# A change to a kernel

A Trainium2 kernel in Tile. Each change is traced through the code before it is run; then its result is given, and at the end why.

## The inputs

From the reference program:

~~~python
kernel_name = 'mk_seq_postln_d1_jaxref_r4_a7640d'
_drawn_inputs = setup_inputs
def setup_inputs(seed: int=0):
    np.random.seed(seed)
    _w = jnp.asarray
    def _L0_attn_setup():
        import jax, jax.numpy as jnp
        import numpy as np
        B, S, D, H = (2, 512, 512, 16)
        HD = D // H
        key = jax.random.key(seed)
        kx, kq, kk, kv, ko = jax.random.split(key, 5)
        scale = 1.0 / np.sqrt(D)
        return {'x': jax.random.normal(kx, (B, S, D), dtype=jnp.float32), 'wq': jax.random.normal(kq, (D, D), dtype=jnp.float32) * scale, 'wk': jax.random.normal(kk, (D, D), dtype=jnp.float32) * scale, 'wv': jax.random.normal(kv, (D, D), dtype=jnp.float32) * scale, 'wo': jax.random.normal(ko, (D, D), dtype=jnp.float32) * scale}
    _L0_attn_in = _L0_attn_setup()
    def _L0_ffn_setup():
        import jax, jax.numpy as jnp
        import numpy as np
        RANK = 64
        SCALING = 1.0 / RANK
        TEMPERATURE = 1.0
        key = jax.random.key(seed)
        k_x, k_a, k_b, k_w = jax.random.split(key, 4)
        B_, S, D = (4, 512, 512)
        E, R, O = (8, RANK, 512)
        x = jax.random.normal(k_x, (B_, S, D), dtype=jnp.float32)
        A = jax.random.normal(k_a, (E, R, D), dtype=jnp.float32) * (1.0 / np.sqrt(D))
        Bw = jax.random.normal(k_b, (E, O, R), dtype=jnp.float32) * 0.02
        Wr = jax.random.normal(k_w, (E, D), dtype=jnp.float32) * (1.0 / np.sqrt(D))
        br = jnp.zeros((E,), dtype=jnp.float32)
        return {'x': x, 'A': A, 'B': Bw, 'Wr': Wr, 'br': br}
    _L0_ffn_in = _L0_ffn_setup()
    _d = {'L0_attn_x': _L0_attn_in['x'], 'L0_attn_wq': _L0_attn_in['wq'], 'L0_attn_wk': _L0_attn_in['wk'], 'L0_attn_wv': _L0_attn_in['wv'], 'L0_attn_wo': _L0_attn_in['wo'], 'L0_ffn_A': _L0_ffn_in['A'], 'L0_ffn_B': _L0_ffn_in['B'], 'L0_ffn_Wr': _L0_ffn_in['Wr'], 'L0_ffn_br': _L0_ffn_in['br']}
    _x0 = _d['L0_attn_x']
    _d['L0_attn_x'] = jax.random.normal(jax.random.fold_in(jax.random.key(seed), 1), (4, 1024, 512), dtype=_x0.dtype)
    del _x0
    return _d
def setup_inputs(seed=0):
    import zlib
    import numpy as np
    out = dict(_drawn_inputs(seed))
    spreads = {'L0_ffn_br': (0.0, 0.8)}
    factors = {'L0_ffn_A': 8.0, 'L0_ffn_B': 8.0, 'L0_ffn_Wr': 8.0}
    for name, (base, spread) in spreads.items():
        noise = np.random.default_rng([zlib.crc32(name.encode()), seed]).standard_normal(out[name].shape)
        drawn = base * np.exp(spread * noise) if base else spread * noise
        out[name] = jnp.asarray(drawn.astype(out[name].dtype))
    for name, factor in factors.items():
        out[name] = (out[name] * factor).astype(out[name].dtype)
    return out
~~~

## The kernel

This version passes the check below. Parts that the changes do not touch are left out, as marked.

~~~python
from contextlib import ExitStack
import concourse.bass as bass
import concourse.tile as tile
from concourse import mybir
from concourse.bass import ts
from concourse.masks import make_identity
from concourse._compat import with_exitstack
F32 = mybir.dt.float32
BF16 = mybir.dt.bfloat16
I32 = mybir.dt.int32
U32 = mybir.dt.uint32
AF = mybir.ActivationFunctionType
ALU = mybir.AluOpType
AX = mybir.AxisListType
PSUM = bass.MemoryType.PSUM
P = 128
HD = 32
GH = P // HD
QC = 256
NP = 3
EPS = 1e-5
def keep_order(tc):
    last = {}
    for i in list(tc.nc.cur_bb.bb.instructions):
        if i.engine in last:
            tc.add_manual_dep(
# ... lines 27 to 29 left out
                reason="program order",
            )
        last[i.engine] = i
@with_exitstack
def attention_then_experts(
    ctx: ExitStack,
    tc: tile.TileContext,
    x: bass.AP,
    xt: bass.AP,
    wq: bass.AP,
    wk: bass.AP,
    wv: bass.AP,
# ... lines 42 to 47 stand in the diff
    rank: int,
):
    nc = tc.nc
    pe, act, dve, pool, sync = nc.tensor, nc.scalar, nc.vector, nc.gpsimd, nc.sync
    B, S, D = x.shape
    E = wr.shape[1]
    C = D // P
    NK = S // P
# ... lines 56 to 68 stand in the diff
    dram = ctx.enter_context(tc.tile_pool(name="dram", bufs=1, space=bass.MemoryType.DRAM))
    psum = ctx.enter_context(tc.tile_pool(name="psum", bufs=1, space=PSUM))
    banks = [psum.tile([P, 512], F32, tag=f"bank{i}", name=f"bank{i}") for i in range(8)]
    turn_of = [0]
    def bank():
        turn_of[0] += 1
# ... lines 75 to 81 stand in the diff
        return t
    wq_sb, load_wq = weight("wq", wq)
    wk_sb, load_wk = weight("wk", wk)
# ... lines 85 to 92 stand in the diff
    pool.tensor_copy(ident_b, ident)
    ones_b = const.tile([P, P], BF16, tag="ones_b", name="ones_b")
    pool.memset(ones_b, 1.0)
    ones = const.tile([P, HD], F32, tag="ones", name="ones")
    pool.memset(ones, 1.0)
    power = const.tile([P, TQ], F32, tag="power", name="power")
    pool.memset(power, -0.5)
    rev = const.tile([P, NT, E], F32, tag="rev", name="rev")
    for e in range(E):
        pool.memset(rev[:, :, e], float(E - e))
    before_f = work.tile([P, P], F32, tag="both", name="before_f")
    pool.memset(before_f, 1.0)
    pool.affine_select(
        out=before_f,
        in_=before_f,
        compare_op=ALU.is_gt,
        fill=0.0,
        base=0,
        pattern=[[1, P]],
        channel_multiplier=-1,
    )
    before = const.tile([P, P], BF16, tag="before", name="before")
    pool.tensor_copy(before, before_f)
    upto = const.tile([P, E, E], F32, tag="upto", name="upto")
    pool.memset(upto, 0.0)
    for e in range(E):
        pool.memset(upto[:, e, : e + 1], 1.0)
    full = const.tile([P, NT], F32, tag="full", name="full")
    for m in range(NT):
        pool.memset(full[:, m : m + 1], float(P * m))
    order = const.tile([P, NX], F32, tag="order", name="order")
    for j in range(NX):
# ... lines 125 to 210 stand in the diff
            r = slice(j * HD, j * HD + NP)
# ... lines 212 to 218 stand in the diff
        for k in range(2):
# ... lines 220 to 231 stand in the diff
        if kp == 0:
            dens[u, c] = work.tile([P, GH * QC], F32, tag="dens", name="dens")
            pool.tensor_add(
                dens[u, c],
# ... lines 236 to 266 stand in the diff
        var = work.tile([P, TQ], F32, tag="var", name="var")
        pool.tensor_scalar_add(var, mv[:, :, 1], EPS)
        rstd = work.tile([P, TQ], F32, tag="rstd", name="rstd")
        pool.tensor_tensor(rstd, var, power, ALU.pow)
        return rstd
    def stats(mv, i, h):
# ... lines 273 to 307 stand in the diff
                ps = bank()
                for c in range(C):
                    pe.transpose(ps[:, ts(c, P)], self.h[TQ * n + i][:, ts(c, P)], ident)
                act.copy(self.hT[:, i], ps.rearrange("p (c q) -> p c q", q=P))
        def logits(self, n):
            if n == 0:
                self.lg = work.tile([P, NT, E], F32, tag="lg", name="lg", bufs=1)
            ps = bank()[:, : TQ * E].rearrange("p (t e) -> p t e", e=E)
            for i in range(TQ):
                for c in range(C):
                    pe.matmul(ps[:, i, :], self.hT[:, i, c, :], wr_sb[:, c, :], start=(c == 0), stop=(c == C - 1))
            dve.tensor_add(self.lg[:, ts(n, TQ), :], ps, br_sb.unsqueeze(1).to_broadcast((P, TQ, E)))
        def weigh_experts(self):
            best = work.tile([P, NT], F32, tag="best", name="best")
            dve.tensor_reduce(best, self.lg, axis=AX.X, op=ALU.max)
            dve.tensor_sub(self.lg, self.lg, best.unsqueeze(2).to_broadcast((P, NT, E)))
            self.ex = work.tile([P, NT, E], F32, tag="ex", name="ex", bufs=1)
            act.activation(self.ex, self.lg, AF.Exp)
        def choose(self):
            every = (P, NT, E)
            pick = work.tile([P, NT, E], F32, tag="pick", name="pick", bufs=1)
            dve.tensor_scalar(pick, self.lg, 0.0, None, ALU.is_equal)
            dve.tensor_mul(pick, pick, rev)
            first = work.tile([P, NT], F32, tag="first", name="first")
            dve.tensor_reduce(first, pick, axis=AX.X, op=ALU.max)
            self.one = work.tile([P, NT + 1, E], BF16, tag="one", name="one", bufs=1)
            dve.tensor_tensor(self.one[:, :NT], pick, first.unsqueeze(2).to_broadcast(every), ALU.is_equal)
            pool.memset(self.one[:, NT], 0.0)
            den = work.tile([P, NT], F32, tag="den", name="den")
            dve.tensor_reduce(den, self.ex, axis=AX.X, op=ALU.add)
            gate = work.tile([P, NT], F32, tag="gate", name="gate")
# ... lines 339 to 354 left out
        def seat(self):
# ... lines 356 to 366 left out
            tiles = work.tile([P, E], F32, tag="tiles", name="tiles")
            dve.tensor_reduce(tiles, wide[:, :E], axis=AX.X, op=ALU.add)
            dve.tensor_mul(wide[:, :E], tiles.unsqueeze(1).to_broadcast((P, E, E)), upto)
            end = work.tile([P, E], F32, tag="end", name="end")
            dve.tensor_reduce(end, wide[:, :E], axis=AX.X, op=ALU.add)
            base = work.tile([P, E], F32, tag="base", name="base")
# ... lines 373 to 376 left out
            slot = work.tile([P, NT], F32, tag="slot", name="slot")
            dve.tensor_reduce(slot, some, axis=AX.X, op=ALU.add)
            self.slot = work.tile([P, NT], U32, tag="slot_i", name="slot_i")
            dve.tensor_copy(self.slot, slot)
            dve.tensor_tensor(
                wide,
                end.unsqueeze(1).to_broadcast((P, NX, E)),
                order.unsqueeze(2).to_broadcast((P, NX, E)),
                ALU.is_le,
            )
            whose = work.tile([P, NX], F32, tag="whose", name="whose")
            dve.tensor_reduce(whose, wide, axis=AX.X, op=ALU.add)
# ... lines 389 to 406 stand in the diff
                self.expert[j] = sync.value_load(self.whose[0:1, j : j + 1], min_val=0, max_val=E - 1)
                self.wa[k, i] = work.tile([P, C, R], F32, tag="wa", name="wa", bufs=4)
                sync.dma_start(self.wa[k, i], wa[bass.ds(self.expert[j], 1)].rearrange("e p c r -> (e p) c r"))
        def load_down(self, k):
            self.wb[k] = work.tile([P, D], F32, tag="wb", name="wb", bufs=2)
            for i in range(2):
                sync.dma_start(
                    self.wb[k][ts(i, R), :],
                    wb[bass.ds(self.expert[2 * k + i], 1)].rearrange("e r d -> (e r) d"),
                )
        def turn_tokens(self, k):
            self.xT[k] = work.tile([P, TQ, C, P], F32, tag="hT", name="xsT")
# ... lines 419 to 423 left out
        def up(self, k):
            ps = bank()
            for c in range(C):
                for i in range(2):
                    pe.matmul(
                        ps[ts(i, R), :P], self.wa[k, i][:, c, :], self.xT[k][:, i, c, :], start=(c == 0), stop=(c == C - 1)
                    )
            self.u[k] = work.tile([P, P], F32, tag="u", name="u")
            act.copy(self.u[k], ps[:, :P])
        def down(self, k):
            tiles = [bank() for _ in range(2)]
            for i, ps in enumerate(tiles):
                pe.matmul(ps, self.u[k][ts(i, R), :], self.wb[k][ts(i, R), :], start=True, stop=True)
            mv = self.y_mv[k] = work.tile([P, TQ, 2], F32, tag="y_mv", name="y_mv")
            for i, ps in enumerate(tiles):
# ... lines 439 to 449 stand in the diff
                    in_=t[:, :D],
                    in_offset=None,
                    bounds_check=B * S - 1,
                    oob_is_err=False,
                )
        def step(self, x):
            if 0 <= x - 1 < NT:
                self.up(x - 1)
            if 0 <= x - 2 < NT:
# ... lines 459 to 583 stand in the diff
):
    import numpy as np
    import concourse.bacc as bacc
    from concourse.bass_utils import run_bass_kernel_spmd
    x, A, Bw, br = (np.asarray(a) for a in (L0_attn_x, L0_ffn_A, L0_ffn_B, L0_ffn_br))
    E, R, D = A.shape
    layouts = {
        "x": x,
        "xt": x.transpose(0, 2, 1),
        "wq": np.asarray(L0_attn_wq).T,
        "wk": np.asarray(L0_attn_wk).T,
        "wv": np.asarray(L0_attn_wv).T,
# ... lines 596 to 601 stand in the diff
    nc = bacc.Bacc("TRN2", target_bir_lowering=False, num_devices=1)
    arrays, args = {}, []
    for name, a in layouts.items():
        a = np.ascontiguousarray(a)
        arrays[f"in_{name}"] = a
        args.append(nc.dram_tensor(f"in_{name}", a.shape, mybir.dt.from_np(a.dtype), kind="ExternalInput").ap())
    args.append(nc.dram_tensor("out_0", x.shape, F32, kind="ExternalOutput").ap())
    with tile.TileContext(nc) as tc:
        attention_then_experts(tc, *args, R)
    r = run_bass_kernel_spmd(nc, [arrays], core_ids=[0])
    return r.results[0]["out_0"]
~~~

## The check

Each version is built for the chip and then run in the instruction-level simulator with its race detector on. The run must end, and the outputs must be finite and agree with the reference within bounds. A version can fail by a data race, a semaphore race, a deadlock, NaN or inf, wrong values, a read of memory that it has not written, or a refusal by the build. The simulator fills memory that was never written with NaN and refuses most reads of bytes that still belong to an earlier tile. Tile gives a tile its slot at its first write; tiles of one tag take their slots in the order in which the code first writes them, while other ready work may be reordered; a deadlock over slots is found when the kernel is built. The race detector takes semaphore waits and drains, with what follows from them, as order. Queue order serves between TensorE's matmuls and transposes, except in the row-tile case below; on another engine it does not order a compute instruction's write after an earlier compute instruction's read, whatever the distance. It also counts as data races, when nothing orders them, two engines on one PSUM bank and 32-partition quadrant, reads included; two matmuls from different row tiles of one tiling mode into one bank and quadrant; and two Pool instructions in which different Q7 cores both read or both write the same 16 partitions, the cores being counted from each operand's start partition. A wait on an engine's compute instruction covers its earlier compute instructions. Most reads of SBUF or PSUM bytes last written under another tensor's name are refused, padding included.

## Change 1, to the kernel above

~~~diff
--- before.py
+++ after.py
@@ -42,6 +42,7 @@
     wo: bass.AP,
     wa: bass.AP,
     wb: bass.AP,
+    wu: bass.AP,
     wr: bass.AP,
     br: bass.AP,
     out: bass.AP,
@@ -56,13 +57,16 @@
     NQ = S // QC
     TQ = QC // P
     NS = 2 * NK
+    KP = NK // 2
     HT = NK // 2
+    TS = 2 * HT
+    H2 = D // 2
     R = rank
     NT = S // P
     NX = 2 * NT
     W = D + 2
     NOWHERE = 1 << 20
-    assert P == 2 * R and NT + E - 1 <= NX and NS == NQ * NK // 2
+    assert P == 2 * R and NT + E - 1 <= NX and NS == NQ * KP == 2 * TS and E * R == D
     scaling = 1.0 / rank
     const = ctx.enter_context(tc.tile_pool(name="const", bufs=1))
     work = ctx.enter_context(tc.tile_pool(name="work", bufs=2))
@@ -75,7 +79,8 @@
         return banks[(turn_of[0] - 1) % len(banks)]
     def weight(name, src):
         w = const.tile([P, C, src.shape[1]], F32, tag=name, name=name)
-        return w, lambda eng: eng.dma_start(w, src.rearrange("(c p) o -> p c o", p=P))
+        rows = src.rearrange("(c p) o -> p c o", p=P)
+        return w, lambda eng, cols: eng.dma_start(w[:, :, cols], rows[:, :, cols])
     def load_xt(b, n):
         t = work.tile([P, C, QC], F32, tag="xT", name="xT", bufs=3)
         sync.dma_start(t, xt[b].rearrange("(c p) s -> p c s", p=P)[:, :, ts(n, QC)])
@@ -85,8 +90,13 @@
     wv_sb, load_wv = weight("wv", wv)
     wo_sb, load_wo = weight("wo", wo)
     wr_sb, load_wr = weight("wr", wr)
-    load_wq(sync)
-    load_wk(act)
+    load_wq(sync, slice(0, P))
+    load_wk(act, slice(0, P))
+    first_xt = [load_xt(0, n) for n in range(2)]
+    load_wv(act, slice(0, H2))
+    load_wq(sync, slice(P, D))
+    load_wk(act, slice(P, D))
+    load_wv(act, slice(H2, D))
     ident = const.tile([P, P], F32, tag="ident", name="ident")
     make_identity(nc, ident)
     ident_b = const.tile([P, P], BF16, tag="ident_b", name="ident_b")
@@ -125,86 +135,103 @@
         pool.memset(order[:, j : j + 1], float(j))
     place_of = const.tile([P, B * NT], I32, tag="place_of", name="place_of")
     pool.iota(place_of, pattern=[[P, B * NT]], base=0, channel_multiplier=1)
-    nothing = work.tile([P, W], F32, tag="h", name="nothing", bufs=NT)
+    nothing = const.tile([P, W], F32, tag="nothing", name="nothing")
     pool.memset(nothing, 0.0)
     pool.memset(nothing[:, D + 1 :].bitcast(I32), NOWHERE)
-    sorted_x = [dram.tile([NX * P, W], F32, tag=f"sorted{b}", name=f"sorted{b}") for b in range(B)]
+    sorted_x = [dram.tile([NX * P, W], F32, tag=f"sorted{b}", name=f"sorted{b}") for b in range(B - 1)]
     spread_m = [const.tile([P, HT, GH, HD], BF16, tag=f"sm{i}", name=f"sm{i}") for i in range(2)]
     for t in spread_m:
         pool.memset(t, 0.0)
-    load_wv(nc.gpsimd)
-    load_wo(nc.gpsimd)
-    load_wr(nc.gpsimd)
+    expand_f = work.tile([E, E, R], F32, tag="dens", name="expand_f")
+    pool.memset(expand_f, 0.0)
+    pool.affine_select(
+        out=expand_f,
+        in_=expand_f,
+        compare_op=ALU.not_equal,
+        fill=1.0,
+        base=0,
+        pattern=[[-1, E], [0, R]],
+        channel_multiplier=1,
+    )
+    expand = const.tile([E, E * R], BF16, tag="expand", name="expand")
+    pool.tensor_copy(expand, expand_f.rearrange("e i r -> e (i r)"))
+    load_wo(nc.gpsimd, slice(0, D))
+    load_wr(nc.gpsimd, slice(0, E))
     br_sb = const.tile([P, E], F32, tag="br", name="br_sb")
     nc.gpsimd.dma_start(br_sb, br.to_broadcast((P, E)))
     def split(n, parts, name):
         pool.tensor_copy(parts[0], n)
         r = n
         for i in range(1, NP):
-            rest = work.tile(list(n.shape), F32, tag=name, name=name, bufs=4)
+            rest = work.tile(list(n.shape), F32, tag=name, name=name, bufs=2)
             pool.tensor_tensor(rest, r, parts[i - 1], ALU.subtract)
             pool.tensor_copy(parts[i], rest)
             r = rest
     units = [(b, g) for b in range(B) for g in range(C)]
-    qk, vS, mT, aT, top, probs, dens = {}, {}, {}, {}, {}, {}, {}
-    def project_qk(u, n):
-        b, g = units[u]
-        s = {}
-        def load():
-            s["x"] = load_xt(b, n)
-        def run():
-            if n == 0:
-                qk[u] = work.tile([P, 2, S], F32, tag="qk", name="qk", bufs=3)
-            ps = bank()
-            for i, w in enumerate((wq_sb, wk_sb)):
-                for c in range(C):
-                    pe.matmul(
-                        ps[:, ts(i, QC)], w[:, c, ts(g, P)], s["x"][:, c, :], start=(c == 0), stop=(c == C - 1)
-                    )
-            act.copy(qk[u][:, :, ts(n, QC)], ps.rearrange("p (i q) -> p i q", q=QC))
-        return load, run
-    def project_v(b, n):
-        s = {}
-        def load():
-            s["x"] = load_xt(b, n)
-        def row(t):
-            def f():
-                if n == 0 and t == 0:
-                    vS[b] = [work.tile([P, NK, D // 2], F32, tag="v", name="v", bufs=3) for _ in range(2)]
-                ps = bank()
-                for c in range(C):
-                    pe.matmul(ps, s["x"][:, c, ts(t, P)], wv_sb[:, c, :], start=(c == 0), stop=(c == C - 1))
-                for i in range(2):
-                    act.copy(vS[b][i][:, n * TQ + t, :], ps[:, ts(i, D // 2)])
-            return f
-        return [(load if t == 0 else None, row(t)) for t in range(TQ)]
-    def scores(u, s):
-        t, n = divmod(s, 2)
-        if s == 0:
-            top[u] = work.tile([P, NK, GH, 2], F32, tag="top", name="top")
+    U = len(units)
+    LAST = U - C
+    maxima = [(u, t, n) for u in range(LAST) for t in range(NK) for n in range(2)]
+    maxima += [(LAST + g, TQ * c + t, n) for c in range(NQ) for g in range(C) for t in range(TQ) for n in range(2)]
+    weights = [(u, c, kp) for u in range(LAST) for c in range(NQ) for kp in range(KP)]
+    weights += [(LAST + g, c, kp) for c in range(NQ) for g in range(C) for kp in range(KP)]
+    qT, kT, vS, mT, aT, top, probs, dens = {}, {}, {}, {}, {}, {}, {}, {}
+    class Load:
+        def __init__(self, b, n):
+            self.b, self.n, self.x = b, n, None
+        def __call__(self):
+            self.x = load_xt(self.b, self.n)
+    def project_q(u, x):
+        ps = bank()[:, :QC]
+        for c in range(C):
+            pe.matmul(ps, wq_sb[:, c, ts(units[u][1], P)], x.x[:, c, :], start=(c == 0), stop=(c == C - 1))
+        qT[u, x.n] = work.tile([P, QC], F32, tag="q", name="q", bufs=3 * NQ)
+        act.copy(qT[u, x.n], ps)
+    def project_k(u, x):
+        if x.n == 0:
+            kT[u] = work.tile([P, S], F32, tag="k", name="k", bufs=5)
+        ps = bank()[:, :QC]
+        for c in range(C):
+            pe.matmul(ps, wk_sb[:, c, ts(units[u][1], P)], x.x[:, c, :], start=(c == 0), stop=(c == C - 1))
+        act.copy(kT[u][:, ts(x.n, QC)], ps)
+    def project_v(h, x, t):
+        if x.n == 0 and t == 0:
+            vS[x.b, h] = work.tile([P, NK, H2], F32, tag="v", name="v", bufs=3)
+        ps = bank()[:, :H2]
+        for c in range(C):
+            pe.matmul(ps, x.x[:, c, ts(t, P)], wv_sb[:, c, ts(h, H2)], start=(c == 0), stop=(c == C - 1))
+        act.copy(vS[x.b, h][:, x.n * TQ + t, :], ps)
+    def scores(s):
+        u, t, n = maxima[s]
+        i, here = divmod(s, TS)
+        if here == 0:
+            top[i] = work.tile([P, HT, GH, 2], F32, tag="top", name="top")
         tiles = [bank() for _ in range(GH)]
+        q = qT[u, t // TQ]
         for j, ps in enumerate(tiles):
             r = slice(j * HD, (j + 1) * HD)
-            pe.matmul(ps, qk[u][r, 0, ts(t, P)], qk[u][r, 1, ts(n, 512)], start=True, stop=True)
+            pe.matmul(ps, q[r, ts(t % TQ, P)], kT[u][r, ts(n, 512)], start=True, stop=True)
         for j, ps in enumerate(tiles):
-            dve.tensor_reduce(top[u][:, t, j, n : n + 1], ps, axis=AX.X, op=ALU.max, negate=True)
-        if s % (NS // 2) == NS // 2 - 1:
-            h = s // (NS // 2)
+            dve.tensor_reduce(top[i][:, here // 2, j, n : n + 1], ps, axis=AX.X, op=ALU.max, negate=True)
+        if here == TS - 1:
             m = work.tile([P, HT, GH], F32, tag="m", name="m")
-            parts = [spread_m[h][:, :, :, i] for i in range(NP)]
-            dve.tensor_reduce(m, top[u][:, ts(h, HT), :, :], axis=AX.X, op=ALU.min)
+            parts = [spread_m[i % 2][:, :, :, p] for p in range(NP)]
+            dve.tensor_reduce(m, top[i], axis=AX.X, op=ALU.min)
             split(m, parts, "mrest")
-    def turn_m(u, h):
+    def turn_m(i):
         ps = bank()
         for t in range(HT):
             pe.matmul(
-                ps[:, ts(t, P)], spread_m[h][:, t, :, :].rearrange("p j i -> p (j i)"), ident_b, start=True, stop=True
+                ps[:, ts(t, P)],
+                spread_m[i % 2][:, t, :, :].rearrange("p j i -> p (j i)"),
+                ident_b,
+                start=True,
+                stop=True,
             )
-        mT[u, h] = work.tile([P, HT * P], BF16, tag="mT", name="mT", bufs=3)
-        act.copy(mT[u, h], ps)
-    def weigh(u, s):
-        c, kp = divmod(s, NK // 2)
-        h, off = divmod(c * QC, HT * P)
+        mT[i] = work.tile([P, HT * P], BF16, tag="mT", name="mT", bufs=3)
+        act.copy(mT[i], ps)
+    def weigh(s):
+        u, c, kp = weights[s]
+        m = mT[s // TS][:, ts(s % TS // KP, QC)]
         tiles = [bank() for _ in range(GH)]
         rows = [slice(j * HD, (j + 1) * HD) for j in range(GH)]
         for j, ps in enumerate(tiles):
@@ -212,7 +239,7 @@
             pe.matmul(
                 ps.rearrange("p (k q) -> p k q", q=QC),
                 ones_b[r, :],
-                mT[u, h][r, off : off + QC].unsqueeze(1).to_broadcast((NP, 2, QC)),
+                m[r, :].unsqueeze(1).to_broadcast((NP, 2, QC)),
                 start=True,
                 stop=False,
             )
@@ -220,12 +247,12 @@
             for r, ps in zip(rows, tiles):
                 pe.matmul(
                     ps[:, ts(k, QC)],
-                    qk[u][r, 1, ts(2 * kp + k, P)],
-                    qk[u][r, 0, ts(c, QC)],
+                    kT[u][r, ts(2 * kp + k, P)],
+                    qT[u, c][r, :],
                     start=False,
                     stop=(k == 1),
                 )
-        pr = work.tile([P, 2, GH, QC], F32, tag="probs", name="probs", bufs=5)
+        pr = work.tile([P, 2, GH, QC], F32, tag="probs", name="probs", bufs=KP)
         probs[u, c, kp] = pr
         for j, ps in enumerate(tiles):
             act.activation(pr[:, :, j, :], ps.rearrange("p (k q) -> p k q", q=QC), AF.Exp)
@@ -236,31 +263,51 @@
                 pr[:, 0].rearrange("p j q -> p (j q)"),
                 pr[:, 1].rearrange("p j q -> p (j q)"),
             )
-        else:
+        elif 2 * kp < added(u):
             for k in range(2):
                 pool.tensor_add(dens[u, c], dens[u, c], pr[:, k].rearrange("p j q -> p (j q)"))
+    def added(u):
+        return NK if 0 < units[u][0] < B - 1 else NK - 2
+    def sum_up(ps, tiles):
+        for i, w in enumerate(tiles):
+            for j in range(GH):
+                pe.matmul(
+                    ps[j * HD : (j + 1) * HD, :], ones, w[:, j, :], start=(i == 0), stop=(i == len(tiles) - 1)
+                )
     def combine(u, c):
         b, g = units[u]
         ps = bank()
-        v = vS[b][g // 2]
+        v = vS[b, g // 2]
         for k in range(NK):
             for j in range(GH):
                 col = (g % 2) * P + j * HD
                 pe.matmul(
-                    ps[j * HD : (j + 1) * HD, 0:QC],
+                    ps[j * HD : (j + 1) * HD, :QC],
                     v[:, k, col : col + HD],
                     probs[u, c, k // 2][:, k % 2, j, :],
                     start=(k == 0),
                     stop=(k == NK - 1),
                 )
-        for j in range(GH):
-            pe.matmul(
-                ps[j * HD : (j + 1) * HD, QC : 2 * QC], ones, dens[u, c][:, ts(j, QC)], start=True, stop=True
-            )
         both = work.tile([P, 2 * QC], F32, tag="both", name="both")
+        if added(u) == NK:
+            act.copy(both[:, :QC], ps[:, :QC])
+            return both
+        sum_up(
+            ps[:, QC:],
+            [probs[u, c, k // 2][:, k % 2] for k in range(added(u), NK)]
+            + [dens[u, c].rearrange("p (j q) -> p j q", q=QC)],
+        )
         act.copy(both, ps)
+        divide(u, c, both)
+    def settle(u, c, both):
+        ps = bank()[:, :QC]
+        sum_up(ps, [dens[u, c].rearrange("p (j q) -> p j q", q=QC)])
+        act.copy(both[:, QC:], ps)
+        divide(u, c, both)
+    def divide(u, c, both):
+        b, g = units[u]
         dve.reciprocal(both[:, QC:], both[:, QC:])
-        aT[b, g, c] = work.tile([P, QC], F32, tag="aT", name="aT", bufs=17)
+        aT[b, g, c] = work.tile([P, QC], F32, tag="aT", name="aT", bufs=16)
         dve.tensor_mul(aT[b, g, c], both[:, :QC], both[:, QC:])
     out_rows = out.rearrange("b s d -> (b s) d")
     def finish_stats(mv):
@@ -273,35 +320,46 @@
         st = work.tile([P, 6], F32, tag="st", name="st")
         dve.bn_stats(st, h)
         dve.bn_aggr(mv[:, i, :], st)
-    def apply(h, mv, rstd, i):
-        dve.tensor_scalar(h, h, mv[:, i, 0:1], rstd[:, i : i + 1], ALU.subtract, ALU.mult)
+    def center(mv, rstd):
+        n = work.tile([P, TQ], F32, tag="shift", name="shift")
+        dve.scalar_tensor_tensor(n, mv[:, :, 0], -1.0, rstd, ALU.mult, ALU.mult)
+        return n
+    def apply(h, shift, rstd, i):
+        act.activation(h, h, AF.Identity, bias=shift[:, i : i + 1], scale=rstd[:, i : i + 1])
+    def add_projection(b, n, i, half, h):
+        ps = bank()[:, :H2]
+        for c in range(C):
+            pe.matmul(
+                ps, aT[b, c, n][:, ts(i, P)], wo_sb[:, c, ts(half, H2)], start=(c == 0), stop=(c == C - 1)
+            )
+        h = h[:, ts(half, H2)]
+        dve.tensor_add(h, ps, h)
     class After:
         def __init__(self, b):
             self.b = b
             self.h, self.mv, self.rstd = {}, {}, {}
             self.x, self.xT, self.wa, self.wb, self.u, self.expert = {}, {}, {}, {}, {}, {}
-            self.y_mv = {}
+            self.y_mv, self.y_rstd, self.scatters, self.steps = {}, {}, [], []
         def load(self, n):
             for t in (TQ * n, TQ * n + 1):
                 h = self.h[t] = work.tile([P, W], F32, tag="h", name="h", bufs=NT)
                 sync.dma_start(h[:, :D], x[self.b, ts(t, P), :])
                 col = self.b * NT + t
                 pool.tensor_copy(h[:, D + 1 :].bitcast(I32), place_of[:, col : col + 1])
-        def project(self, t):
+        def project(self, t, half):
             n, i = divmod(t, TQ)
-            ps = bank()
-            for c in range(C):
-                pe.matmul(ps, aT[self.b, c, n][:, ts(i, P)], wo_sb[:, c, :], start=(c == 0), stop=(c == C - 1))
-            h = self.h[t][:, :D]
-            dve.tensor_add(h, ps, h)
+            add_projection(self.b, n, i, half, self.h[t])
+            if half == 0:
+                return
             if i == 0:
                 self.mv[n] = work.tile([P, TQ, 2], F32, tag="mv", name="mv")
-            stats(self.mv[n], i, h)
+            stats(self.mv[n], i, self.h[t][:, :D])
             if i == TQ - 1:
                 self.rstd[n] = finish_stats(self.mv[n])
         def norm(self, n):
+            shift = center(self.mv[n], self.rstd[n])
             for i in range(TQ):
-                apply(self.h[TQ * n + i][:, :D], self.mv[n], self.rstd[n], i)
+                apply(self.h[TQ * n + i][:, :D], shift, self.rstd[n], i)
         def turn(self, n):
             self.hT = work.tile([P, TQ, C, P], F32, tag="hT", name="hT")
             for i in range(TQ):
@@ -389,18 +447,28 @@
             self.whose = work.tile([P, NX], I32, tag="whose_i", name="whose_i")
             dve.tensor_scalar(self.whose, whose, float(E - 1), None, ALU.min)
         def scatter(self, t):
-            pool.indirect_dma_start(
+            i = pool.indirect_dma_start(
                 out=sorted_x[self.b],
                 out_offset=bass.IndirectOffsetOnAxis(ap=self.slot[:, t : t + 1], axis=0),
                 in_=self.h.pop(t),
                 in_offset=None,
                 bounds_check=NX * P - 1,
                 oob_is_err=False,
-            )
+            ).ins
+            for other in self.scatters:
+                tc.declare_no_dep(i, other, reason="other rows")
+            self.scatters.append(i)
         def load_tokens(self, k):
             for i in range(2):
                 self.x[k, i] = work.tile([P, W], F32, tag="h", name="x", bufs=NT)
-                sync.dma_start(self.x[k, i], sorted_x[self.b][ts(2 * k + i, P), :])
+                load = sync.dma_start(self.x[k, i], sorted_x[self.b][ts(2 * k + i, P), :]).ins
+                for other in self.scatters:
+                    tc.add_manual_dep(
+                        load,
+                        other.name,
+                        mybir.DependencyInfo(mybir.DependencyClass.Sync, mybir.DependencyReason.DATA),
+                        reason="any row",
+                    )
         def load_up(self, k):
             for i in range(2):
                 j = 2 * k + i
@@ -439,11 +507,12 @@
                 t = self.x[k, i]
                 dve.scalar_tensor_tensor(t[:, :D], ps, t[:, D : D + 1], t[:, :D], ALU.mult, ALU.add)
                 stats(mv, i, t[:, :D])
+            self.y_rstd[k] = finish_stats(mv)
         def finish(self, k):
-            rstd = finish_stats(self.y_mv[k])
+            shift = center(self.y_mv[k], self.y_rstd[k])
             for i in range(2):
                 t = self.x[k, i]
-                apply(t[:, :D], self.y_mv[k], rstd, i)
+                apply(t[:, :D], shift, self.y_rstd[k], i)
                 pool.indirect_dma_start(
                     out=out_rows,
                     out_offset=bass.IndirectOffsetOnAxis(ap=t[:, D + 1 :].bitcast(U32), axis=0),
@@ -459,125 +528,322 @@
                 self.down(x - 2)
             if x < NT:
                 self.turn_tokens(x)
-    steps = [(u, s) for u in range(-1, len(units)) for s in range(NS)]
-    fill = {at: [] for at in range(len(steps) + NS)}
-    small = {at: [] for at in range(len(steps) + 8 * NS)}
-    early = {at: [] for at in range(len(steps) + NS)}
-    def at(u, s):
-        return (u + 1) * NS + s
-    def put(where, load, run):
-        fill[where].append(run)
-        if load:
-            early[max(where - 2, 0)].append(load)
-    free = {u: [] for u in range(-1, len(units) + 1)}
-    for u in range(-1, len(units)):
-        slots = list(range(NS))
-        if u >= 0:
-            for c in range(NQ):
-                where = at(u, (c + 1) * (NS // NQ))
-                fill.setdefault(where, []).append(lambda u=u, c=c: combine(u, c))
-            slots = [s for s in slots if s % (NS // NQ)]
-        if u == -1:
-            others = [p for n in range(NQ) for p in project_v(0, n)]
-            others += [project_qk(1, n) for n in range(NQ)]
-            for i, (load, run) in enumerate(others):
-                put(at(-1, (i * NS) // len(others)), load, run)
-            continue
-        b, g = units[u]
+    places = {}
+    class Last:
+        def __init__(self, n):
+            self.n = n
+            self.h = [places["h"][:, (TQ * n + i) % C, :] for i in range(TQ)]
+        def load(self):
+            for i in range(TQ):
+                sync.dma_start(self.h[i], x[B - 1, ts(TQ * self.n + i, P), :])
+        def add(self, mv, i):
+            stats(mv, i, self.h[i])
+            if i == TQ - 1:
+                self.rstd = finish_stats(mv)
+        def project(self, i, half):
+            add_projection(B - 1, self.n, i, half, self.h[i])
+            if half == 0:
+                return
+            if i == 0:
+                self.mv = work.tile([P, TQ, 2], F32, tag="mv", name="mv")
+            self.add(self.mv, i)
+        def norm(self):
+            shift = center(self.mv, self.rstd)
+            for i in range(TQ):
+                apply(self.h[i], shift, self.rstd, i)
+        def turn(self):
+            self.hT = work.tile([P, C, QC], F32, tag="xT", name="lT", bufs=3)
+            for i in range(TQ):
+                ps = bank()
+                for c in range(C):
+                    pe.transpose(ps[:, ts(c, P)], self.h[i][:, ts(c, P)], ident)
+                act.copy(self.hT[:, :, ts(i, P)], ps.rearrange("p (c q) -> p c q", q=P))
+        def logits(self):
+            ps = bank()[:, : TQ * E].rearrange("p (t e) -> p t e", e=E)
+            for i in range(TQ):
+                for c in range(C):
+                    pe.matmul(
+                        ps[:, i, :], self.hT[:, c, ts(i, P)], wr_sb[:, c, :], start=(c == 0), stop=(c == C - 1)
+                    )
+            every = (P, TQ, E)
+            lg = self.lg = work.tile([P, TQ, E], F32, tag="lg2", name="lg2", bufs=1)
+            dve.tensor_add(lg, ps, br_sb.unsqueeze(1).to_broadcast(every))
+            best = work.tile([P, TQ], F32, tag="best2", name="best2", bufs=1)
+            dve.tensor_reduce(best, lg, axis=AX.X, op=ALU.max)
+            dve.tensor_sub(lg, lg, best.unsqueeze(2).to_broadcast(every))
+            self.ex = work.tile([P, TQ, E], F32, tag="ex2", name="ex2", bufs=1)
+            act.activation(self.ex, lg, AF.Exp)
+        def choose(self):
+            every = (P, TQ, E)
+            pick = work.tile([P, TQ, E], F32, tag="pick2", name="pick2", bufs=1)
+            dve.tensor_scalar(pick, self.lg, 0.0, None, ALU.is_equal)
+            dve.tensor_mul(pick, pick, rev[:, :TQ])
+            first = work.tile([P, TQ], F32, tag="first2", name="first2", bufs=1)
+            dve.tensor_reduce(first, pick, axis=AX.X, op=ALU.max)
+            self.one = work.tile([P, TQ, E], BF16, tag="one2", name="one2", bufs=1)
+            dve.tensor_tensor(self.one, pick, first.unsqueeze(2).to_broadcast(every), ALU.is_equal)
+            den = work.tile([P, TQ], F32, tag="den2", name="den2", bufs=1)
+            dve.tensor_reduce(den, self.ex, axis=AX.X, op=ALU.add)
+            self.gate = work.tile([P, TQ], F32, tag="gate2", name="gate2")
+            dve.reciprocal(self.gate, den)
+            dve.tensor_scalar_mul(self.gate, self.gate, scaling)
+        def turn_one(self):
+            ps = bank()
+            for i in range(TQ):
+                pe.matmul(ps[:E, ts(i, P)], self.one[:, i, :], ident_b, start=True, stop=True)
+            self.oT = work.tile([E, QC], BF16, tag="oT", name="oT", bufs=1)
+            act.copy(self.oT, ps[:E, :QC])
+        def up(self, k):
+            if k == 0:
+                self.u = work.tile([P, C, QC], F32, tag="xT", name="lu", bufs=3)
+            ps = bank()[:, :QC]
+            for c in range(C):
+                pe.matmul(ps, places["wu"][:, c, ts(k, P)], self.hT[:, c, :], start=(c == 0), stop=(c == C - 1))
+            act.copy(self.u[:, k, :], ps)
+        def mask(self):
+            for k in range(0, C, 2):
+                ps = bank()
+                for i in range(2):
+                    pe.matmul(ps[:, ts(i, QC)], expand[:, ts(k + i, P)], self.oT, start=True, stop=True)
+                u = self.u[:, k : k + 2, :]
+                dve.tensor_mul(u, ps.rearrange("p (i q) -> p i q", q=QC), u)
+        def down(self, i, half):
+            ps = bank()[:, :H2]
+            for k in range(C):
+                pe.matmul(
+                    ps, self.u[:, k, ts(i, P)], places["wd"][:, k, ts(half, H2)], start=(k == 0), stop=(k == C - 1)
+                )
+            h = self.h[i][:, ts(half, H2)]
+            dve.scalar_tensor_tensor(h, ps, self.gate[:, i : i + 1], h, ALU.mult, ALU.add)
+            if half == 0:
+                return
+            if i == 0:
+                self.mv = work.tile([P, TQ, 2], F32, tag="y_mv", name="y_mv2")
+            self.add(self.mv, i)
+        def finish(self):
+            self.norm()
+            for i in range(TQ):
+                sync.dma_start(out[B - 1, ts(TQ * self.n + i, P), :], self.h[i])
+    N = len(weights) + NS
+    COST_S, COST_T, COST_AV = 4 * 512, 512 + 4 * 512, 4 * NK * QC
+    HALF = 4 * C * QC
+    SHORTEST = 8800
+    pieces, loads = [], {}
+    base = [0] * (N + 8 * NS)
+    small = {i: [] for i in range(len(base))}
+    early = {i: [] for i in range(len(base))}
+    busy = set()
+    class Piece:
+        def __init__(self, run, cost, first, last, after=(), load=None, then=(), kind=""):
+            self.run, self.cost, self.first, self.last, self.kind = run, cost, first, last, kind
+            self.after, self.load, self.then, self.step = after, load, then, None
+            pieces.append(self)
+        def ready(self, i):
+            return self.first <= i and all(p.step is not None and p.step + gap <= i for p, gap in self.after)
+    def later(i, cost, f, *args):
+        base[i] += cost
+        small[i].append(lambda: f(*args))
+    def start_of(u):
+        return NS * (u + 1)
+    for i in range(len(weights)):
+        base[i] += COST_S
+        base[i + NS] += COST_T
+        u, c, kp = weights[i]
+        if kp == KP - 1:
+            base[i + NS] += COST_AV
+            busy.add(i + NS)
+    summed = {}
+    for i, (u, c, kp) in enumerate(weights):
+        if kp == KP - 1 and added(u) == NK:
+            later(i + NS + 2, 1024, lambda u=u, c=c: settle(u, c, summed.pop((u, c))))
+    for i in range(len(weights) // TS):
+        later(TS * i + TS + 2, 512, turn_m, i)
+    for u in range(1, LAST):
         for n in range(NQ):
-            if u + 2 < len(units):
-                put(at(u, 4 * n + 1), *project_qk(u + 2, n))
-        slots = [s for s in slots if s % 4 != 1]
-        if g >= C // 2 and b + 1 < B:
-            vs = [p for n in range(NQ) for p in project_v(b + 1, n)]
-            mine = vs[(g - C // 2) * NK // 2 : (g - C // 2 + 1) * NK // 2]
-            for i, p in enumerate(mine):
-                put(at(u, 4 * i + 2), *p)
-            slots = [s for s in slots if s % 4 != 2]
-        free[u] = slots
-    def place(r, places):
-        def soon(where, f, *args):
-            small[where].append(lambda: f(*args))
-        for t, where in enumerate(places[:NT]):
-            fill[where].append(lambda t=t: r.project(t))
+            x_in = Load(units[u][0], n)
+            first = max(start_of(u - 3) + KP * (n + 1), 0)
+            for f in (project_q, project_k):
+                Piece(lambda f=f, u=u, x_in=x_in: f(u, x_in), HALF, first, start_of(u - 1) - 1, load=x_in)
+    for gs in ((0, 1), (2,), (3,)):
+        for n in range(NQ):
+            x_in = Load(B - 1, n)
+            for g in gs:
+                u = LAST + g
+                first = start_of(LAST - 3) if g < 3 else start_of(LAST - 2)
+                if g == 2:
+                    first = start_of(LAST - 3) + NS // 2
+                last = start_of(LAST - 2) + NS + KP * g - 1
+                for f in (project_q, project_k) if n == 0 else (project_k,):
+                    Piece(lambda f=f, u=u, x_in=x_in: f(u, x_in), HALF, first, last, load=x_in, kind="k")
+    for n in range(1, NQ):
+        for pair in ((0, 1), (2, 3)):
+            x_in = Load(B - 1, n)
+            first = start_of(LAST - 3 + n) + KP * (pair[1] + 1)
+            last = start_of(LAST - 1) + NS * n + KP * pair[0] - 1
+            if n == NQ - 1:
+                last = min(last, start_of(LAST) + NS + 2)
+            for g in pair:
+                Piece(lambda g=g, x_in=x_in: project_q(LAST + g, x_in), HALF, first, last, load=x_in)
+    for b in range(B):
+        for h in range(2):
+            for n in range(NQ):
+                x_in = Load(b, n)
+                first = max(start_of(C * (b - 1)) + 2 * NS * h, 0)
+                last = start_of(C * b) + KP - 2 + (2 * NS * h if b < B - 1 else 2 * KP * h)
+                for t in range(TQ):
+                    run = lambda h=h, x_in=x_in, t=t: project_v(h, x_in, t)
+                    Piece(run, HALF, first, last, load=x_in, kind="v")
+    rest = [After(b) for b in range(B - 1)]
+    for b, r in enumerate(rest):
+        end = start_of(C * b + C)
+        for i in range(4):
+            part = sorted_x[b].rearrange("(i j p) w -> i p j w", p=P, i=4)[i]
+            early[start_of(b * C + i) + 6].append(
+                lambda part=part: sync.dma_start(part, nothing.unsqueeze(1).to_broadcast((P, NX // 4, W)))
+            )
+        p = None
+        for t in range(NT):
             n, i = divmod(t, TQ)
-            if i == 0:
-                early[where - 3].append(lambda n=n: r.load(n))
-            else:
-                soon(where + 1, r.norm, n)
-                soon(where + 2, r.turn, n)
-                soon(where + 3, r.logits, n)
-        where += 3
-        soon(where, r.weigh_experts)
-        soon(where + 1, r.choose)
-        soon(where + 2, r.count)
-        soon(where + 2, r.seat)
-        for t in range(NT):
-            soon(where + 3 + t // 2, r.scatter, t)
-        places = [i for i in places if where + 11 < i and (i < where + 14 or i % 4 == 3)]
-        assert len(places) == NT + 2
-        for k, at in enumerate(places):
-            fill[at].append(lambda k=k: r.step(k))
-            if k < NT:
-                early[at - 2].append(lambda k=k: r.load_tokens(k))
-                early[at].append(lambda k=k: r.load_up(k))
-                early[places[k + 1]].append(lambda k=k: r.load_down(k))
-                soon(places[k + 2] + 1, r.finish, k)
-    for b in range(1, B):
-        place(After(b - 1), [at(u, s) for u in range(b * C, (b + 1) * C) for s in free[u]])
+            for half in range(2):
+                then = []
+                if i == TQ - 1 and half == 1:
+                    then = [(1, 0, r.norm, n), (2, 2200, r.turn, n), (3, 2400, r.logits, n)]
+                    if n == NQ - 1:
+                        then += [(3, 0, r.weigh_experts), (4, 0, r.choose), (6, 600, r.count), (6, 0, r.seat)]
+                        then += [(7 + k // 4, 0, r.scatter, k) for k in range(NT)]
+                p = Piece(
+                    lambda r=r, t=t, half=half: r.project(t, half),
+                    HALF,
+                    end - NS + KP * (n + 1) + 2,
+                    end - NS + KP * (n + 1) + 8,
+                    after=[(p, 0)] if p else (),
+                    load=loads.setdefault((b, n), lambda r=r, n=n: r.load(n)),
+                    then=then,
+                )
+        for k in range(NT + 2):
+            p = Piece(
+                lambda r=r, k=k: r.step(k),
+                3 * 2200,
+                end + 16 + 2 * k,
+                end + 22 + (5 * k) // 2,
+                after=[(p, 2 if k else 12)],
+                then=[(1, 0, r.finish, k - 2)] if k >= 2 else [],
+            )
+            r.steps.append(p)
+    last = {}
+    def on_last(n, f, *args):
+        def run():
+            if n not in last:
+                last[n] = Last(n)
+            getattr(last[n], f)(*args)
+        return run
     for n in range(NQ):
-        load, run = project_qk(0, n)
-        load()
-        run()
-    for t in sorted_x:
-        sync.dma_start(t.rearrange("(j p) w -> p j w", p=P), nothing.unsqueeze(1).to_broadcast((P, NX, W)))
-    for i, (u, s) in enumerate(steps):
-        for f in early.get(i, []):
+        a = start_of(LAST) + NS * n + NS - 1
+        p, ups, downs = None, [], []
+        for i in range(TQ):
+            for half in range(2):
+                then = []
+                if i == TQ - 1 and half == 1:
+                    then = [(1, 0, on_last(n, "norm")), (2, 2200, on_last(n, "turn")), (3, 2400, on_last(n, "logits"))]
+                    then += [(4, 0, on_last(n, "choose")), (5, 300, on_last(n, "turn_one"))]
+                p = Piece(
+                    on_last(n, "project", i, half),
+                    HALF,
+                    a + 3,
+                    a + 8,
+                    after=[(p, 0)] if p else (),
+                    load=loads.setdefault((B - 1, n), on_last(n, "load")),
+                    then=then,
+                )
+        for k in range(C):
+            ups.append(Piece(on_last(n, "up", k), HALF, a + 8, a + 12, after=[(p, 3)]))
+        q = Piece(on_last(n, "mask"), 1024, a + 10, a + 14, after=[(p, 6)] + [(o, 1) for o in ups])
+        for i in range(TQ):
+            for half in range(2):
+                done = i == TQ - 1 and half == 1
+                then = [(1, 0, on_last(n, "finish"))] if done else []
+                Piece(on_last(n, "down", i, half), HALF, a + 12, a + 18, after=[(q, 1)], then=then)
+    for i in range(len(base)):
+        todo = [p for p in pieces if p.step is None]
+        if not todo:
+            break
+        def levels(when):
+            total, room, seen, j = 0, 0, 0, i
+            of = sorted(todo, key=when)
+            for p, after in zip(of, of[1:] + [None]):
+                total += p.cost
+                end = N if after is None else min(when(after), N)
+                while j < end:
+                    if j not in busy:
+                        room, seen = room + base[j], seen + 1
+                    j += 1
+                if seen and (after is None or when(after) > when(p)):
+                    yield when(after) if after else N, (total + room) / seen
+        supply = list(levels(lambda p: p.first))
+        level = SHORTEST
+        for step, l in levels(lambda p: p.last + 1):
+            level = max(level, min([l] + [most for when, most in supply if when <= step]))
+        length = base[i]
+        while True:
+            able = [p for p in todo if p.step is None and p.ready(i)]
+            begun = {p.load for p in pieces if p.step is not None and isinstance(p.load, Load)}
+            p = min(able, key=lambda p: (p.last > i, p.load not in begun, p.last), default=None)
+            if p is None or (p.last > i and (i in busy or length + p.cost / 2 > level)):
+                break
+            assert p.last >= i or i >= N, (i, p.last)
+            p.step = i
+            length += p.cost
+            for gap, cost, f, *args in p.then:
+                later(i + gap, cost, f, *args)
+    fill = {i: [p for p in pieces if p.step == i] for i in range(len(base))}
+    spans = {}
+    for p in pieces:
+        if p.load:
+            f, l = spans.get(p.load, (p.step, p.step))
+            spans[p.load] = min(f, p.step), max(l, p.step)
+    before_this = [-1, -1, -1]
+    for load, (f, l) in sorted(spans.items(), key=lambda e: e[1]):
+        where = max(f - 3, 0)
+        if isinstance(load, Load):
+            where = max(where, before_this[-3] + 1)
+            assert where <= f
+            before_this.append(max(l, before_this[-1]))
+        early[where].append(load)
+    for r in rest:
+        for k in range(NT):
+            early[r.steps[k].step - 2].append(lambda r=r, k=k: r.load_tokens(k))
+            early[r.steps[k].step].append(lambda r=r, k=k: r.load_up(k))
+            early[r.steps[k + 1].step].append(lambda r=r, k=k: r.load_down(k))
+    def take(name, pool_, tag, bufs, src=None):
+        t = places[name] = pool_.tile([P, C, D], F32, tag=tag, name=name, bufs=bufs)
+        if src is not None:
+            sync.dma_start(t, src.rearrange("(c p) o -> p c o", p=P))
+    last_k, last_v = (1 + max(p.step for p in pieces if p.kind == kind) for kind in "kv")
+    early[last_k].append(lambda: take("wu", const, "wk", 1, wu))
+    early[last_v].insert(0, lambda: take("h", const, "wv", 1))
+    early[start_of(LAST)].append(lambda: take("wd", work, "v", 3, wb.rearrange("e r d -> (e r) d")))
+    x_in = [Load(0, n) for n in range(NQ)]
+    for n in range(NQ):
+        if n < len(first_xt):
+            x_in[n].x = first_xt[n]
+        else:
+            x_in[n]()
+        project_q(0, x_in[n])
+        project_k(0, x_in[n])
+    for i in range(len(base)):
+        for f in early[i]:
             f()
-        if u >= 0:
-            weigh(u, s)
-        if u + 1 < len(units):
-            scores(u + 1, s)
-        for h in range(2):
-            if u + 1 < len(units) and s == h * (NS // 2) + NS // 2 - 1:
-                small.setdefault(i + 3, []).insert(0, lambda u=u, h=h: turn_m(u + 1, h))
-        for f in small.get(i, []):
+        if NS <= i < N:
+            weigh(i - NS)
+        if i < len(maxima):
+            scores(i)
+        if i in busy:
+            u, c, _ = weights[i - NS]
+            summed[u, c] = combine(u, c)
+        for f in small[i]:
             f()
-        for f in fill.get(i, []):
-            f()
-    for f in small.get(len(steps), []) + fill.get(len(steps), []):
-        f()
-    r = After(B - 1)
-    for n in range(NQ):
-        r.load(n)
-    for n in range(NQ + 3):
-        if n < NQ:
-            for i in range(TQ):
-                r.project(TQ * n + i)
-        for f, k in ((r.logits, n - 3), (r.turn, n - 2), (r.norm, n - 1)):
-            if 0 <= k < NQ:
-                f(k)
-    r.weigh_experts()
-    r.choose()
-    r.count()
-    r.seat()
-    for t in range(NT):
-        r.scatter(t)
-    for k in range(3):
-        r.load_tokens(k)
-    for k in range(2):
-        r.load_up(k)
-        r.load_down(k)
-    for k in range(NT + 2):
-        r.step(k)
-        if k >= 2:
-            r.finish(k - 2)
-            if k + 1 < NT:
-                r.load_tokens(k + 1)
-        if 0 < k and k + 1 < NT:
-            r.load_up(k + 1)
-        if 1 < k and k < NT:
-            r.load_down(k)
+        for p in fill[i]:
+            p.run()
     keep_order(tc)
 def kernel(
     L0_attn_x, L0_attn_wq, L0_attn_wk, L0_attn_wv, L0_attn_wo, L0_ffn_A, L0_ffn_B, L0_ffn_Wr, L0_ffn_br
@@ -596,6 +862,7 @@
         "wo": np.asarray(L0_attn_wo).T,
         "wa": A.transpose(0, 2, 1).reshape(E, D // P, P, R).transpose(0, 2, 1, 3),
         "wb": Bw.transpose(0, 2, 1),
+        "wu": A.transpose(2, 0, 1).reshape(D, E * R),
         "wr": np.asarray(L0_ffn_Wr).T,
         "br": br.reshape(1, E),
     }
~~~

### Trace

1. The diff, in order.
   - New input `wu`. Weight loads are split by columns, and `load_xt(0, 0..1)` is hoisted.
   - `nothing` moves to `const`; `sorted_x` now has B-1 tiles; `expand` is built through tag `dens`.
   - `qk` splits into tag `q` (12 bufs) and tag `k` (5). `v` becomes per half. `probs` goes 5→4, `aT` 17→16, `mrest` 4→2.
   - `scores`, `turn_m` and `weigh` are indexed by flat lists. `combine` sums the last probabilities itself or leaves that to `settle`.
   - `apply` moves to ACT. Scatters get `declare_no_dep`, and token loads get manual Sync edges.
   - A dense expert path `Last` serves batch 3, on reused slots of `wk`, `wv`, `v` and `xT`.
   - A planner places `Piece` objects instead of fixed steps.

2. Constants: NK=8, NQ=4, NS=16, KP=4, TS=8, LAST=12. The assert holds: 16 = 4·4 = 2·8, and 8·64=512. Weights number 256 and N=272. Unit u<12 is weighed at steps 16(u+1)..+15 and scored at 16u..+15. For batch 3 the order is (c, g): scored at 192+16c+4g, weighed 16 steps later.

3. Does the flat index of `mT` match? Maxima i·8..i·8+7 cover two 256-query chunks in the same order as weights i·8..i·8+7, in the last batch too. `turn_m(i)` runs at 8i+10 and its first reader at 8i+16. `spread_m[i % 2]` is rewritten at 8i+23. With three `mT` slots, `mT[i+3]` is written at 8i+34, after the last use at 8i+23. Closed.

4. `v` slots (3). (b,0) is needed at start+3 and its deadline is start+2. (3,1) is first needed by unit 14 at 219, with deadline 218. (1,1) may start at 48, and unit 1's last combine is at 47. `wd` is taken at 208, after unit 11's last combine at 207 freed (2,1). Three live tiles remain. Both sizes are 8192 bytes. Closed.

5. `wv` slot: `places["h"]` is made at `last_v` ≤ 219. The earliest `Last.load` is 226-3=223. `wu` is taken after the last `k` piece, whose deadline is 203, and `wk_sb` has no reader after that. Its slot holds [P, C, D] exactly. Closed.

6. `xT` slots: the n=3 query projections have deadline 226, and of the other `Load` readers only the n=2 query projections of units 14 and 15 may run later, to 231. `Last.turn` comes no earlier than 228. `lT` and `lu` of one n end by a+18, and the next `turn` is at a+21 or later. Closed.

7. `aT` with 16: batch b's n=0 projections end by end-4, freeing four slots before the new batch's first write at end+3 or end+5. Later chunks free four more each by end, end+4 and end+8. `probs` with 4: `combine` reads all four before the next `weigh` in PE order. `dens` has one extra tile while `settle` waits two steps. Closed.

8. `combine`: `ps[:, QC:]` starts groups in the bank of finished groups. By the Trainium skill's page on PSUM, `first_mm` clears bits and not data, so the finished left half survives. With `added(u)`=6, `dens` holds k=0..5 and the kp=3 tile is summed on PE; with 8, `settle` covers everything. Each key is tiled exactly once.

9. `Last` numerics: `wu` column e·64+r equals row e·64+r of `wb`. The `expand` select keeps 0 where p≠e and fills 1 where p=e, so `mask` keeps the chosen expert's rows. `gate` is the reciprocal of the exponential sum times `scaling`, as before. Each `mask` multiply and each `down` addition has one PSUM tensor input. `ps[:E]` and `expand` start at partition 0. `apply` computes rstd·h − mean·rstd on ACT, equal to the old form. Rows of `places["h"]` repeat every two n, and `load` for n+2 comes after `finish` of n.

10. Scatter order: `declare_no_dep` frees scatters of one batch from each other. Their slots are distinct rows, so no bytes are shared. The zero fills precede them, and the first scatter's wait stands ahead of the others in the same Pool queue. Does a token load see every scatter? The manual Sync edge runs to each element of `self.scatters`, and `load_tokens(0)` comes at least 10 steps after the last projection, while scatters come at +7 and +8. All eight are in the list. Closed, as long as rows are compared and not the whole tensor.

11. `h` tag: eight slots are freed by scatters at +7 and +8, before token loads at +10. The finishes of batch b end by end+45, and the next `load` comes at end+51 or later. `rstd`, `mv` and `y_mv` each have at most two live.

12. `q` and `k` slots in steady state: `q[u, n]` may start at 16(u-2)+4(n+1), one step after `q[u-3, n]` is last read. Twelve fit exactly; `k` has four live of five.

13. The hand-over to batch 3 is looser. `first` for units 12 and 13 is 160, while unit 9 is weighed until 175. With units 9, 10 and 11 complete, `q` holds 12 at 160..163 and 11 at 164..167, so `q[12, 0]` before 164 or `q[13, 0]` before 168 would find no slot. The ACT copy would then wait on a later weigh of PE, a cycle over eight banks. Unit 14's `k` from 168 would be a sixth tile if placed before 176. Does the planner place them so early?

14. The planner takes pieces at their deadline first, then those whose load has begun, then the earliest deadline. At 160 the competitors are unit 11's n=3 pair (deadline 175) and `After(1)` steps of cost 6600 from 160+2k (deadline 166 and on). A non-busy step has base 4608 before `later` adds to it. Average demand of about 82000 per unit over 12 such steps gives a level near 11500. By deadline alone, 160, 162, 164 and 166 take `step` pieces, 161 takes the pair, 165 takes `q[12, 0]`, and `q[13, 0]` falls near 169. That fits. A chain one step later would leave 162 open. For `k[14]`, ten pieces of units 12 and 13 come first, which likely moves it past 176. The exact levels are not settled by hand.

15. Space, as the growth is small but near the limit. Large work tags total 168192 bytes: 12288+12288+20480+24576+32768+8192+4096+16384+3072+16640+8192+4096+4096+1024. `const` is about 40200. Printed small tiles are about 4000. The sum is about 212400 of about 212800, and omitted lines hold a few more tiles. Against the old version, the growth is about 2.5 KiB after the cuts to `probs`, `aT` and `mrest`. Tight, and not settled by the printed lines.

16. Weighing. No certain fault was found in indices, banks or values. The riskiest new access is the write of `q[12, 0]` and `q[13, 0]` into a 12-slot tag; it is closed only by the planner's deadline order, `min(able, key=...)`, with the `After` steps ahead of it. A slot deadlock ranks first among the possible failures, then space. The forecast is a pass, with moderate confidence.

Verdict before the run: it passes the check (chance of passing: 64 in 100).

### Result

The version deadlocked.

~~~text
DeadlockException: Deadlock detected!
Tile k_10121 (needed by I-10126, InstTensorCopy from kernel.py::195) is waiting for a slot of tag 'k' (without tag= or offset=, a tile's tag is its name) of pool 'work' (bufs=5); all of that tag's slots are held by k_6788, k_7937, k_8592, k_8638, k_9737.
Tile xT_10176 (needed by I-10177, InstDMACopy from kernel.py::86) is waiting for a slot of tag 'xT' (without tag= or offset=, a tile's tag is its name) of pool 'work' (bufs=3); all of that tag's slots are held by xT_10031, xT_10132, xT_10134.
If the tiles on a line above must be live at the same time, raise bufs= for their tag or give some of them another tag.
  line 876, in kernel: with tile.TileContext(nc) as tc:
~~~

## Trying a fix

Steps 13 and 14 found the surplus `k` tile and left it to the planner. Five slots stay held, so `k_10121` must be a sixth tile. Close numbers `k_8592` and `k_8638` fit units 12 and 13, which share a load; that makes `k_10121` likely unit 15, allowed from 176 while unit 10 reads until 191.

~~~diff
--- before.py
+++ after.py
@@ -670,7 +670,5 @@
             for g in gs:
                 u = LAST + g
-                first = start_of(LAST - 3) if g < 3 else start_of(LAST - 2)
-                if g == 2:
-                    first = start_of(LAST - 3) + NS // 2
+                first = start_of(LAST - 3) + NS // 2 if g < 2 else start_of(LAST - 4 + g)
                 last = start_of(LAST - 2) + NS + KP * g - 1
                 for f in (project_q, project_k) if n == 0 else (project_k,):
~~~

Units 12 and 13 now start at 168, unit 14 at 176 and unit 15 at 192, after units 9 and 10 are last read at 175 and 191. At most five `k` and twelve `q` tiles are then live, with no bytes added. The `xT` wait should vanish as a consequence. Risks are the replanned loads meeting `assert where <= f`, unit 15's narrow window up to 203, and the space total that step 15 left open. A pass is likelier than not. Chance of passing: 68 in 100.

The patched version passed the check.

The run confirms that the narrower windows remove the deadlock, the `xT` wait included; the patched version was not run on a chip. It does not show which unit `k_10121` served, nor that the 168 start for units 12 and 13 was needed. The patch cures the fault and gives up only earlier placement of the last batch's projections. The first sentence of this section credits the trace too widely: step 13 names "Unit 14's `k` from 168", never unit 15.

## Why change 1 failed

The deciding rule comes from the stated check: a tile gets its slot at its first write, in code order. A sixth `k` tile therefore waits for the oldest unit's last `weigh`. Here calls that it waits for are written later, and they need banks that ACT empties behind the stuck copy. Before the change, `project_qk(u + 2, n)` at fixed steps kept three `qk` tiles for three bufs.

On a chip. The build stops while the instructions are being ordered, so no program exists and nothing reaches a chip.

The trace in hindsight. Step 13 computed the right hazard for `k[14]` before 176, but never gave unit 15 the same test: `else start_of(LAST - 2)` allows it at 176 while units 10 to 14 can hold all five slots, until 191. Step 14 then rested the matter on "likely moves it past 176", an estimate that it admitted was not settled by hand. `ready` checks `first` and `after`, with no slot count, so the printed windows permitted an overflow. Comparing each `first` with 16(u-3), the step after unit u-5's last read, would have shown both.

Step 16 named the `q` writes as riskiest and called them closed by deadline order; `min(able, key=...)` enforces deadlines, not releases. No run shows that those writes failed, but the old windows did allow them before 164 and 168, which the patched version forbids with its start at 168. Step 12's count of four live holds for the steady state. The space worry of step 15 is not a fault: the patched version has the same tiles and builds.

To carry over. When a planner places first writes of slotted tiles inside windows, compare every unit's earliest permitted step, the last unit's included, with the last read of the tile whose slot it needs. A deadline-ordered choice does not supply that bound.
